# A change to a kernel

A Trainium2 kernel in raw Bass. Each change is traced through the code before it is run; then its result is given, and at the end why.

## The inputs

The reference program's inputs, by name, type and shape:

~~~text
L0_attn_x: float32 [1, 2048, 128]
L0_attn_ln_g: float32 [128]
L0_attn_ln_b: float32 [128]
L0_attn_w1_w: float32 [128, 128]
L0_attn_w1_b: float32 [128]
L0_attn_v1_w: float32 [128, 128]
L0_attn_v1_b: float32 [128]
L0_attn_w2_w: float32 [128, 128]
L0_attn_w2_b: float32 [128]
L0_attn_conv_w: float32 [128, 1, 3]
L0_attn_A_log: float32 [128, 16]
L0_attn_D_skip: float32 [128]
L0_attn_W_dt: float32 [128, 128]
L0_attn_b_dt: float32 [128]
L0_attn_W_B: float32 [128, 16]
L0_attn_W_C: float32 [128, 16]
L0_ffn_Wr: float32 [128, 8]
L0_ffn_br: float32 [8]
L0_ffn_W1: float32 [8, 128, 512]
L0_ffn_b1: float32 [8, 512]
L0_ffn_W2: float32 [8, 512, 128]
L0_ffn_b2: float32 [8, 128]
L0_c: float32 [1, 128]
L0_wmod: float32 [128, 768]
L1_attn_Wq: float32 [128, 128]
L1_attn_bq: float32 [128]
L1_attn_Wk: float32 [128, 128]
L1_attn_bk: float32 [128]
L1_attn_Wv: float32 [128, 128]
L1_attn_bv: float32 [128]
L1_attn_Wo: float32 [128, 128]
L1_attn_bo: float32 [128]
L1_ffn_router_w: float32 [8, 128]
L1_ffn_w1: float32 [8, 128, 512]
L1_ffn_w2: float32 [8, 512, 128]
L1_c: float32 [1, 128]
L1_wmod: float32 [128, 768]
~~~

## The kernel

This version passes the check below. Parts that the changes do not touch are left out, as marked.

~~~python
from contextlib import ExitStack
import numpy as np
import concourse.bass as bass
from concourse import mybir
F32 = mybir.dt.float32
BF16 = mybir.dt.bfloat16
ALU = mybir.AluOpType
ACT = mybir.ActivationFunctionType
AX = mybir.AxisListType
D = 128
L = 2048
C = 512
NC = L // C
TILES = L // 128
TPC = C // 128
HALF = L // 2
NS = 16
UNS = 4
EPS = 1e-5
COLS = ["ln_g", "ln_b", "w1_b", "v1_b", "w2_b", "b_dt", "D_skip", "conv0", "conv1", "conv2",
        "c0", "c1", "bq", "bk", "bo", "part1", "part2"]
COL = {n: i for i, n in enumerate(COLS)}
A_LOG = len(COLS)
NCOLS = A_LOG + NS
MATS = ["mean", "ident", "w1", "v1", "w2", "W_dt", "W_BC", "WqT", "WkT", "WvT", "WoT", "group", "rotate", "bv_rows"]
FIRST_MATS = 4
MAT = {n: i for i, n in enumerate(MATS)}
SA, CA, GA, SB, CB, GB = range(6)
NE = 8
HC = 4
CAP = 308
REP = 128 // NE
EARLY = 2
ROUND_MMS = 5
ROUNDS = 8
I32 = mybir.dt.int32
NH = 16
HD = D // NH
UN = 4
KT = TILES
SCALE = float(HD) ** -0.5
THETA = 10000.0
TWO_MINUS_ONES = float(np.array([0xBF80BF80], np.uint32).view(np.float32)[0])
SHIFT = 2
GROUP = 3 * HD
VM = 32
SPAN = L // HD
STORES = NC + 1
STACK_LOADS = 5
def maxima_stream():
    found = []
    for step in range(KT):
        found += [(step, "scores", (step, c)) for c in range(NC)]
        if step and step % 4 == 0:
            found.append((step, "row", step // 4 - 1))
    found.append((KT, "row", KT // 4 - 1))
    return found
STREAM = maxima_stream()
SN = len(STREAM)
RING = 3
assert SN % RING == 2
SCORES = KT * NC
ROWS = KT // 4
AHEAD = 2
def build(nc, xT_in, cols_in, mats_in, wmod_in, bcsel_in, router_in, digits_in, cos_in, sin_in, zero_in, spread_in, moe_in, out):
    with ExitStack() as ctx:
        def sb(name, shape, dt=F32):
            return ctx.enter_context(nc.sbuf_tensor(name, shape, dt))
        def phase():
            inner = ExitStack()
            return inner, lambda name, shape, dt=F32: inner.enter_context(nc.sbuf_tensor(name, shape, dt))
        def sem(name):
            return ctx.enter_context(nc.semaphore(name))
        psum = ctx.enter_context(nc.psum_tensor("psum", [128, 8, C], F32))
        def banks(b, n):
            return psum[:, b:b + n, :].rearrange("p b c -> p (b c)")
# ... lines 77 to 91 left out
        ln_xc = sb("ln_xc", [128, L])
# ... lines 93 to 96 left out
        def col(name):
            return cols[:, COL[name]:COL[name] + 1]
        def mat(name):
            return mats[:, MAT[name], :]
        def modc(layer, j):
            return mod[:, 6 * layer + j:6 * layer + j + 1]
# ... lines 103 to 119 left out
        gates_dram = [nc.dram_tensor(f"gates_dram{n}", (NE, L), F32).ap() for n in range(2)]
        ident_b = sb("ident_b", [128, 128], BF16)
        tile_max = sb("tile_max", [128, KT, NC])
        row_max = sb("row_max", [128, 4, 4])
        max_parts = sb("max_parts", [128, 4, 4, SHIFT], BF16)
# ... lines 125 to 164 left out
        attn_scope, attn_sb = phase()
# ... lines 166 to 169 left out
        attn_scope, attn_sb = phase()
        probs = attn_sb("probs", [128, 4, L])
        qk_parts = [attn_sb(n, [128, 3, L], BF16) for n in ("q_parts", "k_parts")]
# ... lines 173 to 175 left out
        q_stack = attn_sb("q_stack", [128, UN, L], BF16)
        k_stack = attn_sb("k_stack", [128, UN, L], BF16)
        v_all = attn_sb("v_all", [128, KT, NH, HD + 1])
# ... lines 179 to 181 left out
        parts_dram = [nc.dram_tensor(n, (128, 3, L), BF16).ap() for n in ("q_dram", "k_dram")]
        o_dram = nc.dram_tensor("o_dram", (128, NC, C), F32).ap()
        sums_dram = nc.dram_tensor("sums_dram", (NH, NC, C), F32).ap()
# ... lines 185 to 204 left out
        ln_xn_ready = sem("ln_xn_ready")
# ... lines 206 to 250 left out
        parts_stored = sem("parts_stored")
        stack_step, stacks_clear = sem("stack_step"), sem("stacks_clear")
        stack_in = [sem(f"stack_in{u}") for u in range(UN)]
        av_ps, v_pad, v_all_ready, v_head_ready = sem("av_ps"), sem("v_pad"), sem("v_all_ready"), sem("v_head_ready")
        s1_ps, s1_read, row_copied, max_step, max_parts_ready = (sem(n) for n in ("s1_ps", "s1_read", "row_copied", "max_step", "max_parts_ready"))
        s2_ps, p_ready, pv_done, o_copied = (sem(n) for n in ("s2_ps", "p_ready", "pv_done", "o_copied"))
# ... lines 257 to 273 left out
        def c_bank(hf, k):
            return 2 if k == 0 else (6, 4)[hf]
        def chunk(t, c):
            return t[:, c * C:(c + 1) * C]
        def half(t, hf):
            return t[:, hf * HALF:(hf + 1) * HALF]
        @block.sync
        def _(sp):
            sp.dma_start(cols[:], cols_in).then_inc(params_in, 16)
            sp.dma_start(mats[:, :FIRST_MATS], mats_in[:, :FIRST_MATS]).then_inc(params_in, 16)
            sp.dma_start(bcsel_f[:], bcsel_in).then_inc(params_in, 16)
            for c in range(NC):
                sp.dma_start(chunk(xT, c), chunk(xT_in, c)).then_inc(x_in[c], 16)
# ... lines 287 to 300 left out
                def gates(e, k):
                    sp.dma_start(gate_bc[:, k, :], gates_dram[layer][bass.ds(e, 1)].rearrange("o t -> (o t)").partition_broadcast(128)).then_inc(m["gates_in"][k], 16)
# ... lines 303 to 326 left out
            def attention():
                sp.wait_ge(ln_in_ready, 3 * NC)
                sp.dma_start(cosT[:], cos_in).then_inc(tables_in, 16)
                sp.dma_start(sinT[:], sin_in).then_inc(tables_in, 16)
                sp.dma_start(spread_sums[:], spread_in).then_inc(tables_in, 16)
                for hf in range(2):
                    sp.wait_ge(lo_ready, 4 * hf + 4)
                    sp.wait_ge(mid_ready, 4 * hf + 4)
                    for j in range(2):
                        at = slice(hf * HALF, (hf + 1) * HALF)
                        sp.dma_start(parts_dram[j][:, :, at], qk_parts[j][:, :, at]).then_inc(parts_stored, 16)
                sp.wait_ge(parts_stored, 64)
                sp.wait_ge(stacks_clear, 1)
                def stack(h, u):
                    rows = bass.ds(h * HD, HD)
                    q, k = q_stack[:, u, :], k_stack[:, u, :]
                    sp.dma_start(q[0:SHIFT].bitcast(F32), zero_in).then_inc(stack_in[u], 16)
                    q_rows = parts_dram[0][rows].rearrange("i b t -> (i b) t").unsqueeze(0).to_broadcast([3, GROUP, L])
                    sp.dma_start(q[SHIFT:SHIFT + 3 * GROUP], q_rows).then_inc(stack_in[u], 16)
                    for a in range(3):
                        lo = SHIFT + a * GROUP
                        k_rows = parts_dram[1][rows, a, :].unsqueeze(1).to_broadcast([HD, 3, L])
                        sp.dma_start(k[lo:lo + GROUP], k_rows).then_inc(stack_in[u], 16)
                def store(u, sums_at, o_at):
                    sp.dma_start(sums_at, o_sb[HD:128:32, u % 2, :]).then_inc(o_stored[u % 2], 16)
                    for j in range(NC):
                        sp.dma_start(o_at(j), o_sb[32 * j:32 * j + HD, u % 2, :]).then_inc(o_stored[u % 2], 16)
                for u in range(UN):
                    stack(u, u)
                with sp.Fori(0, NH // UN - 1) as i:
                    for u in range(UN):
                        h = i * UN + u
                        sp.wait_ge(o_copied, h + 2)
                        store(u, sums_dram[bass.ds(h, 1)].rearrange("o j t -> (o j) t"), lambda j: o_dram[bass.ds(h * HD, HD), j, :])
                        sp.wait_ge(s2_ps, h * 2 * KT + 2 * KT)
                        stack(h + UN, u)
                for u in range(UN):
                    h = NH - UN + u
                    sp.wait_ge(o_copied, h + 2)
                    if u == 0:
                        for k in range(2):
                            sp.wait_ge(o_stored[k], 16 * STORES * (1 + h // 2))
                        sp.dma_start(sums[0:h * HD, :], sums_dram[0:h].rearrange("h j t -> (h j t)").rearrange("(p t) -> p t", t=SPAN)).then_inc(o_in, 16)
                        sp.dma_start(attnT[0:h * HD, :], o_dram[0:h * HD].rearrange("r j t -> r (j t)")).then_inc(o_in, 16)
                    at = slice(h * HD, (h + 1) * HD)
                    store(u, sums[at, :], lambda j: attnT[at, j * C:(j + 1) * C])
# ... lines 373 to 380 left out
        def _(pe):
# ... lines 382 to 418 left out
            def ssm_inputs():
                for c in range(NC):
                    pe.wait_ge(normed_ready, c + 1)
                    mm(psum[:, c, :], mat("w1"), chunk(normT, c), start=True, stop=True).then_inc(x1_ps, 1)
                    mm(psum[:, 4 + c, :], mat("v1"), chunk(normT, c), start=True, stop=True).then_inc(v_ps, 1)
                pe.wait_ge(mats_loaded, 16)
                for c in range(NC):
                    pe.wait_ge(x1_ready, c + 1)
                    pe.wait_ge(v_ready, c + 1)
                    pe.wait_ge(u_ready, c + 1)
                    mm(psum[:, c, :], mat("W_dt"), chunk(uT, c), start=True, stop=True).then_inc(dt_ps, 1)
                    mm(psum[:, 4 + c, :], mat("W_BC"), chunk(uT, c), start=True, stop=True).then_inc(bc_ps, 1)
# ... lines 431 to 437 left out
                def spread_b(hf, n, column):
                    pe.wait_ge(b_copied, n)
                    spread(0, hf, column, b_bc_ready)
                def spread_c(hf, n, k, column):
                    pe.wait_ge(g_ready, n + 1)
                    spread(c_bank(hf, k), hf, column + NS, c_bc_ready)
# ... lines 444 to 579 left out
            def attention():
# ... lines 581 to 584 left out
                def ring(hs, p):
                    before, heads_back = (p - RING, 0) if p >= RING else ((SN - 2, SN - 1, SN - 3)[p], 1)
                    _, kind, x = STREAM[before]
                    if kind == "row":
                        pe.wait_ge(row_copied, hs * ROWS + (x + 1 + ROWS * (1 - heads_back)))
                    else:
                        qt, c = x
                        pe.wait_ge(s1_read, hs * SCORES + (qt * NC + c + 1 + RING - SCORES * heads_back))
                    return psum[:, 4 + p % RING, :]
                def maxima(hs, u, p, turn=0):
                    step, kind, x = STREAM[p]
                    if p == 0:
                        pe.wait_ge(stack_in[u], turn * (16 * STACK_LOADS) + 16 * STACK_LOADS)
                    bank = ring(hs, p)
                    if kind == "scores":
                        qt, c = x
                        i = mm(bank, q_stack[:, u, qt * 128:(qt + 1) * 128], k_stack[:, u, c * C:(c + 1) * C], start=True, stop=True)
                    else:
                        pe.wait_ge(max_parts_ready, hs * 4 + (x + 1))
                        for j in range(4):
                            i = mm(bank[0:SHIFT, j * 128:(j + 1) * 128], max_parts[:, x, j, :], ident_b[:], start=True, stop=True)
                    i.then_inc(s1_ps, 1)
                def scores(h, u, t):
                    if t == 0:
                        pe.wait_ge(row_copied, h * ROWS + 2 * ROWS)
                    pe.wait_ge(p_ready, h * 2 * KT + (t + 1))
                    kt, b = t // 2, t % 2
                    for j in range(2):
                        at = b * HALF + j * C
                        i = mm(psum[:, 2 * b + j, :], k_stack[:, u, kt * 128:(kt + 1) * 128], q_stack[:, u, at:at + C], start=True, stop=True)
                    i.then_inc(s2_ps, 1)
                def values(h, u, kt):
                    if kt == 0:
                        pe.wait_ge(v_head_ready, h + 1)
                        pe.wait_ge(o_copied, h + 1)
                    pe.wait_ge(p_ready, h * 2 * KT + (2 * kt + 4))
                    for j in range(NC):
                        i = mm(psum[32 * j:32 * j + VM, 7, :], v_head[:, u, kt, :], probs[:, kt % 4, j * C:(j + 1) * C],
                               start=kt == 0, stop=kt == KT - 1)
                    i.then_inc(pv_done, 1)
                def head(h, u, turn, following=NH):
                    for kt in range(KT):
                        s = kt + AHEAD
                        mine = [(1, p) for p in range(SN) if STREAM[p][0] == s]
                        if s >= KT:
                            mine += [(2, p) for p in range(SN) if STREAM[p][0] == s - KT]
                        mine = [(d, p) for d, p in mine if d <= following]
                        def take(n):
                            for d, p in mine[:n]:
                                maxima(h + d, (u + d) % UN, p, turn + (u + d) // UN)
                            del mine[:n]
                        late = s == KT
                        scores(h, u, 2 * kt)
                        take(0 if late else 1)
                        scores(h, u, 2 * kt + 1)
                        take(0 if late else 1)
                        if kt:
                            values(h, u, kt - 1)
                        take(len(mine))
                    values(h, u, KT - 1)
                for p in range(SN):
                    maxima(0, 0, p)
                for p in range(SN):
                    if STREAM[p][0] < AHEAD:
                        maxima(1, 1, p)
# ... lines 650 to 654 left out
            def attention_out():
                pe.wait_ge(inv_ready, 1)
                pe.wait_ge(p_ready, 2 + 2 * KT * NH)
                for i in range(HD):
                    j = mm(banks(0, 4)[:, i * SPAN:(i + 1) * SPAN], spread_sums[:, i, :], sums[:], start=True, stop=True)
                    if (i + 1) * SPAN % C == 0:
                        j.then_inc(inv_ps, 1)
                pe.wait_ge(o_copied, 1 + NH)
                for c in range(NC):
                    pe.wait_ge(attn_ready, c + 1)
                    mm(psum[:, 4 + c, :], mat("WoT"), chunk(attnT, c), start=True, stop=True).then_inc(wo_ps, 1)
# ... lines 666 to 681 left out
        def _(act):
# ... lines 683 to 733 left out
            def ssm_scan():
                act.wait_ge(negA_ready, 1)
                for hf in range(2):
                    act.wait_ge(dt_ready, hf + 1)
                    with act.Fori(0, NS // UNS) as i:
                        for k in range(UNS):
                            n = i * UNS + (hf * NS + k)
                            act.wait_ge(b_bc_ready, n + 1)
                            act.wait_ge(dBu_ready, n + 1)
                            f(ssm_b[:, k % 2, :], banks(0, 2), ACT.Identity).then_inc(b_copied, 1)
                            act.wait_ge(scan_done, n + 1)
                            f(ssm_dA[:, k % 2, :], half(dtT, hf), ACT.Exp,
                              scale=negA[:, bass.ds(i * UNS + k, 1)]).then_inc(dA_ready, 1)
# ... lines 747 to 754 left out
            def route(layer):
                m = ms[layer]
                act.wait_ge(m["route_step"], 3)
                f(rt["prob"][:], rt["logit"][:], ACT.Exp).then_inc(m["exp_ready"], 1)
# ... lines 759 to 810 left out
            def attention():
                act.sem_inc(p_ready, 2)
                act.sem_inc(o_copied, 1)
                for k in range(2):
                    act.sem_inc(o_stored[k], 16 * STORES)
                def row(hs, u, p):
                    act.wait_ge(s1_ps, hs * SN + (p + 1))
                    x = STREAM[p][2]
                    f(q_stack[0:SHIFT, u, x * C:(x + 1) * C], psum[0:SHIFT, 4 + p % RING, :], ACT.Identity).then_inc(row_copied, 1)
                def head(h, u, turn, following=True):
                    for t in range(2 * KT):
                        kt, b = t // 2, t % 2
                        act.wait_ge(s2_ps, h * 2 * KT + (t + 1))
                        if b == 0:
                            act.wait_ge(pv_done, h * KT + (kt + 1))
                        f(probs[:, kt % 4, b * HALF:(b + 1) * HALF], banks(2 * b, 2), ACT.Exp, scale=SCALE).then_inc(p_ready, 1)
                        for p in range(SN):
                            at = 2 * (STREAM[p][0] - AHEAD) + (1 if STREAM[p][0] == KT else 2)
                            if following and STREAM[p][1] == "row" and t == at:
                                row(h + 1, (u + 1) % UN, p)
                    act.wait_ge(pv_done, h * KT + (KT + 4))
                    act.wait_ge(o_stored[u % 2], turn * (16 * STORES * UN // 2) + 16 * STORES * (u // 2 + 1))
                    f(o_sb[:, u % 2, :], psum[:, 7, :], ACT.Identity).then_inc(o_copied, 1)
                act.sem_inc(row_copied, ROWS)
                for p in range(SN):
                    if STREAM[p][1] == "row":
                        row(0, 0, p)
                with act.Fori(0, NH // UN - 1) as i:
                    for u in range(UN):
                        head(i * UN + u, u, i)
                for u in range(UN):
                    head(NH - UN + u, u, NH // UN - 1, following=u < UN - 1)
            def attention_out():
                for c in range(NC):
                    act.wait_ge(wo_ps, c + 1)
                    if c >= 2:
                        act.wait_ge(ln_in_ready, 3 * NC + c - 1)
                    f(proj_o[:, c % 2, :], psum[:, 4 + c, :], ACT.Identity, bias=gated_bo[:],
                      scale=modc(1, GA)).then_inc(wo_o_ready, 1)
# ... lines 850 to 865 left out
        def _(pool):
            g = nc.gpsimd
            def ssm_inputs():
                for hf in range(2):
                    pool.wait_ge(bc_r1_ready, hf + 1)
                    g.tensor_copy(half(bc_p2, hf), half(bc_r1, hf)).then_inc(bc_p2_ready, 1)
            def ssm_scan():
                for hf in range(2):
                    pool.wait_ge(dtu_ready, hf + 1)
                    with pool.Fori(0, NS // UNS) as i:
                        for k in range(UNS):
                            n = i * UNS + (hf * NS + k)
                            pool.wait_ge(b_copied, n + 1)
                            pool.wait_ge(scan_done, n + 1)
                            g.tensor_tensor(ssm_dBu[:, k % 2, :], half(dtuT, hf), ssm_b[:, k % 2, :], ALU.mult).then_inc(dBu_ready, 1)
            def experts(layer):
                m = ms[layer]
                def add(n, tb, gated_sem, value):
                    pool.wait_ge(gated_sem, value)
                    pool.wait_ge(m["acc_done"], n + 2)
                    g.tensor_tensor(chunk(moe_acc, tb), chunk(moe_acc, tb), gated[:, tb % 2, :],
                                    ALU.add).then_inc(m["acc_done"], 1)
                if layer == 0:
                    pool.sem_inc(m["acc_done"], 2 + NC)
                    for n in range(NC, EARLY * NC):
                        add(n, n % NC, early_gated, n + 1)
                else:
                    pool.sem_inc(m["acc_done"], 1)
                    pool.wait_ge(ln_in_ready, 2 * NC * (layer + 1))
                    g.memset(moe_acc[:], 0.0).then_inc(m["acc_done"], 1)
                with pool.Fori(0 if layer else 1, NE // 2) as i:
                    for k in range(2):
                        for tb in range(NC):
                            n = i * 2 * NC + (k * NC + tb)
                            add(n, tb, m["out_gated"], n + 3)
            def attention_inputs():
                pool.wait_ge(ln_in_ready, 3 * NC)
                pool.wait_ge(tables_in, 48)
                for m in range(2 * NC):
                    c, j = m // 2, m % 2
                    pool.wait_ge(qk_raw, m + 1)
                    if m >= 2:
                        pool.wait_ge(roped, m - 1)
                    g.tensor_tensor(rope_cos[:, m % 2, :], chunk(qkT[j], c), chunk(cosT, c), ALU.mult).then_inc(cos_ready, 1)
                for t in (q_stack, k_stack):
                    g.memset(t[:].bitcast(F32), 0.0).then_inc(stack_step, 1)
                pool.wait_ge(stack_step, 2)
                g.memset(k_stack[0:SHIFT].bitcast(F32), TWO_MINUS_ONES).then_inc(stacks_clear, 1)
                g.memset(v_head[:], 0.0).then_inc(v_pad, 1)
                g.memset(v_all[:, :, :, HD:HD + 1], 1.0).then_inc(v_pad, 1)
            def attention():
                pool.wait_ge(v_pad, 2)
                pool.wait_ge(v_all_ready, TILES)
                def head(h, u):
                    g.tensor_copy(v_head[:, u, :, 0:HD + 1], v_all[:, :, bass.ds(h, 1), :].rearrange("p k o d -> p k (o d)")).then_inc(v_head_ready, 1)
                for u in range(UN):
                    head(u, u)
                with pool.Fori(1, NH // UN) as i:
                    for u in range(UN):
                        pool.wait_ge(pv_done, i * (UN * KT) + (KT * (u - UN + 1) + 4))
                        head(i * UN + u, u)
            ssm_inputs()
# ... lines 928 to 933 left out
        def _(dve):
# ... lines 935 to 1060 left out
                def wide(t):
                    return t[:].unsqueeze(2).to_broadcast([128, TILES, NE])
                def each(t):
                    return t.unsqueeze(1).to_broadcast([128, TILES, NE])
# ... lines 1065 to 1106 left out
                    v.tensor_scalar(thr["add"][:], psum[:, 6, 0:1], -1.0, digit_size[:, at], ALU.add, ALU.mult).then_inc(m["thr_step"], 1)
# ... lines 1108 to 1155 left out
            def attention_inputs():
# ... lines 1157 to 1164 left out
                def rest(m):
                    c, j = m // 2, m % 2
                    if m >= 2:
                        dve.wait_ge(lo_ready, m - 1)
                    dve.wait_ge(hi_ready, m + 1)
                    dve.wait_ge(roped, m + 1)
                    v.tensor_tensor(qk_rest[:, m % 2, :], chunk(qkT[j], c), chunk(qk_parts[j][:, 0, :], c), ALU.subtract).then_inc(rest_ready, 1)
                def low(m):
                    c, j = m // 2, m % 2
                    dve.wait_ge(mid_ready, m + 1)
                    dve.wait_ge(rest_ready, m + 1)
                    v.tensor_tensor(chunk(qk_parts[j][:, 2, :], c), qk_rest[:, m % 2, :], chunk(qk_parts[j][:, 1, :], c), ALU.subtract).then_inc(lo_ready, 1)
# ... lines 1177 to 1183 left out
                dve.wait_ge(v_pad, 2)
                dve.wait_ge(mats_loaded, 16)
                bv = mat("bv_rows").rearrange("p (h d) -> p h d", h=NH)
                for t in range(TILES):
                    dve.wait_ge(av_ps, TPC * (t // TPC) + TPC)
                    src = psum[:, t // TPC, (t % TPC) * 128:(t % TPC + 1) * 128].rearrange("p (h d) -> p h d", h=NH)
                    v.tensor_tensor(v_all[:, t, :, 0:HD], src, bv, ALU.add).then_inc(v_all_ready, 1)
            def attention():
                dve.sem_inc(s1_read, RING)
                def head(hs, u):
                    for p in range(SN):
                        step, kind, x = STREAM[p]
                        if kind == "row":
                            continue
                        qt, c = x
                        dve.wait_ge(s1_ps, hs * SN + (p + 1))
                        v.tensor_reduce(tile_max[:, qt, c:c + 1], psum[:, 4 + p % RING, :], AX.X, ALU.max).then_inc(s1_read, 1)
                        if qt % 4 == 3 and c == NC - 1:
                            g = qt // 4
                            dve.wait_ge(s1_read, hs * SCORES + ((qt + 1) * NC + RING))
                            v.tensor_reduce(row_max[:, g, :], tile_max[:, 4 * g:4 * g + 4, :], AX.X, ALU.max).then_inc(max_step, 1)
                            dve.wait_ge(max_step, hs * 8 + (2 * g + 1))
                            v.tensor_copy(max_parts[:, g, :, 0], row_max[:, g, :]).then_inc(max_step, 1)
                            dve.wait_ge(max_step, hs * 8 + (2 * g + 2))
                            v.tensor_tensor(max_parts[:, g, :, 1], row_max[:, g, :], max_parts[:, g, :, 0], ALU.subtract).then_inc(max_parts_ready, 1)
                with dve.Fori(0, NH // UN) as i:
                    for u in range(UN):
                        head(i * UN + u, u)
                dve.wait_ge(o_in, 32)
                for k in range(2):
                    dve.wait_ge(o_stored[k], 16 * STORES * (1 + NH // 2))
                v.reciprocal(sums[:], sums[:]).then_inc(inv_ready, 1)
                for c in range(NC):
                    dve.wait_ge(inv_ps, c + 1)
                    v.tensor_tensor(chunk(attnT, c), chunk(attnT, c), psum[:, c, :], ALU.mult).then_inc(attn_ready, 1)
# ... lines 1219 to 1235 left out
def kernel(**inputs):
# ... lines 1237 to 1245 left out
    angles = np.tile(np.repeat(np.arange(L, dtype=np.float32)[:, None] * inv_freq[None, :], 2, axis=1), (1, NH)).T
# ... lines 1247 to 1274 left out
    arrays = {"xT_in": g["L0_attn_x"][0].T, "cols_in": cols, "mats_in": mats, "wmod_in": wmod, "bcsel_in": bcsel,
              "router_in": router, "digits_in": digit.astype(np.int32),
              "cos_in": np.cos(angles), "sin_in": np.sin(angles), "zero_in": np.zeros((SHIFT, L // 2), np.float32),
# ... lines 1278 to 1287 left out
    ins = {k: nc.dram_tensor(k, a.shape, mybir.dt.from_np(a.dtype), kind="ExternalInput").ap() for k, a in arrays.items()}
    moe_in = [[ins.pop(n) for n in e] for e in expert_arrays]
    out = nc.dram_tensor("outT", (128, L), F32, kind="ExternalOutput").ap()
# ... lines 1291 to 1294 left out
~~~

## The check

Each version is built for the chip and then run in the instruction-level simulator with its race detector on. The run must end, and the outputs must be finite and agree with the reference within bounds. A version can fail by a data race, a semaphore race, a deadlock, NaN or inf, wrong values, a read of memory that it has not written, or a refusal by the build. The simulator fills memory that was never written with NaN and refuses most reads of bytes that still belong to an earlier tile.

## Change 1, to the kernel above

~~~diff
--- before.py
+++ after.py
@@ -42,27 +42,31 @@
 THETA = 10000.0
 TWO_MINUS_ONES = float(np.array([0xBF80BF80], np.uint32).view(np.float32)[0])
 SHIFT = 2
-GROUP = 3 * HD
 VM = 32
 SPAN = L // HD
 STORES = NC + 1
-STACK_LOADS = 5
-def maxima_stream():
-    found = []
-    for step in range(KT):
-        found += [(step, "scores", (step, c)) for c in range(NC)]
-        if step and step % 4 == 0:
-            found.append((step, "row", step // 4 - 1))
-    found.append((KT, "row", KT // 4 - 1))
-    return found
-STREAM = maxima_stream()
-SN = len(STREAM)
+PAIRED = 3 * HD
+MAIN = 2 * PAIRED + 2 * HD
+EXT = 64
+STACK_LOADS = 14
+def maxima_order():
+    order = []
+    for hf in range(2):
+        for j in range(TPC):
+            for c in range(NC):
+                order += [(8 * hf + TPC * side + j, c, side) for side in range(2)]
+    return order
+MAXIMA = maxima_order()
+SN = len(MAXIMA)
 RING = 3
-assert SN % RING == 2
-SCORES = KT * NC
-ROWS = KT // 4
-AHEAD = 2
-def build(nc, xT_in, cols_in, mats_in, wmod_in, bcsel_in, router_in, digits_in, cos_in, sin_in, zero_in, spread_in, moe_in, out):
+LEAD = 4
+ROW0_AFTER = 10
+ENTRIES = 2 * KT + 2
+def entry(kt, hf, rows=True):
+    return 2 * kt + hf + (rows and kt > ROW0_AFTER)
+ROW0 = 2 * ROW0_AFTER + 2
+ROW1 = ENTRIES - 1
+def build(nc, xT_in, cols_in, mats_in, wmod_in, bcsel_in, router_in, digits_in, cos_in, sin_in, spread_in, moe_in, out):
     with ExitStack() as ctx:
         def sb(name, shape, dt=F32):
             return ctx.enter_context(nc.sbuf_tensor(name, shape, dt))
@@ -120,8 +124,9 @@
         gates_dram = [nc.dram_tensor(f"gates_dram{n}", (NE, L), F32).ap() for n in range(2)]
         ident_b = sb("ident_b", [128, 128], BF16)
         tile_max = sb("tile_max", [128, KT, NC])
-        row_max = sb("row_max", [128, 4, 4])
-        max_parts = sb("max_parts", [128, 4, 4, SHIFT], BF16)
+        row_max = sb("row_max", [128, KT, 1])
+        no_shift = sb("no_shift", [128, KT // 2, 1])
+        max_parts = sb("max_parts", [128, KT, SHIFT], BF16)
         gated_bo = sb("gated_bo", [128, 1])
         o_sb = sb("o_sb", [128, 2, C])
         sums = sb("sums", [128, SPAN])
@@ -173,13 +178,16 @@
         rope_cos = attn_sb("rope_cos", [128, 2, C])
         rope_sin = attn_sb("rope_sin", [128, 2, C])
         qk_rest = attn_sb("qk_rest", [128, 2, C])
-        q_stack = attn_sb("q_stack", [128, UN, L], BF16)
+        q_stack = attn_sb("q_stack", [128, UN, 2, HALF], BF16)
         k_stack = attn_sb("k_stack", [128, UN, L], BF16)
+        k_ext = [attn_sb("k_ext", [128, 2, L], BF16)[:],
+                 ln_xc[:].bitcast(BF16).rearrange("p (u t) -> p u t", u=2)]
         v_all = attn_sb("v_all", [128, KT, NH, HD + 1])
         v_head = attn_sb("v_head", [128, UN, KT, VM])
         attn_scope.close()
         attnT = h0T
-        parts_dram = [nc.dram_tensor(n, (128, 3, L), BF16).ap() for n in ("q_dram", "k_dram")]
+        q_dram = nc.dram_tensor("q_dram", (128, 3, 2, 2, C), BF16).ap()
+        k_dram = nc.dram_tensor("k_dram", (128, 3, L), BF16).ap()
         o_dram = nc.dram_tensor("o_dram", (128, NC, C), F32).ap()
         sums_dram = nc.dram_tensor("sums_dram", (NH, NC, C), F32).ap()
         params_in = sem("params_in")
@@ -249,10 +257,11 @@
         cos_ready, sin_ready, roped = sem("cos_ready"), sem("sin_ready"), sem("roped")
         hi_ready, rest_ready, mid_ready, lo_ready = (sem(n) for n in ("hi_ready", "rest_ready", "mid_ready", "lo_ready"))
         parts_stored = sem("parts_stored")
-        stack_step, stacks_clear = sem("stack_step"), sem("stacks_clear")
+        stack_zeroed, stacks_clear = sem("stack_zeroed"), sem("stacks_clear")
         stack_in = [sem(f"stack_in{u}") for u in range(UN)]
         av_ps, v_pad, v_all_ready, v_head_ready = sem("av_ps"), sem("v_pad"), sem("v_all_ready"), sem("v_head_ready")
-        s1_ps, s1_read, row_copied, max_step, max_parts_ready = (sem(n) for n in ("s1_ps", "s1_read", "row_copied", "max_step", "max_parts_ready"))
+        s1_ps, s1_read = sem("s1_ps"), sem("s1_read")
+        row_max_ready, max_hi_ready, max_parts_ready = (sem(n) for n in ("row_max_ready", "max_hi_ready", "max_parts_ready"))
         s2_ps, p_ready, pv_done, o_copied = (sem(n) for n in ("s2_ps", "p_ready", "pv_done", "o_copied"))
         o_stored = [sem(f"o_stored{k}") for k in range(2)]
         o_in, inv_ready, inv_ps = (sem(n) for n in ("o_in", "inv_ready", "inv_ps"))
@@ -277,6 +286,25 @@
             return t[:, c * C:(c + 1) * C]
         def half(t, hf):
             return t[:, hf * HALF:(hf + 1) * HALF]
+        def side_rows(side):
+            return slice(EXT * side, EXT * (side + 1))
+        def load_q(eng, h, u):
+            rows, stack = bass.ds(h * HD, HD), q_stack[:, u]
+            for side in range(2):
+                lo = EXT * side
+                every = q_dram[rows, :, side].rearrange("i b f t -> (i b) (f t)")
+                eng.dma_start(stack[lo:lo + 2 * PAIRED, 0, :], every.unsqueeze(0).to_broadcast([2, PAIRED, HALF])).then_inc(stack_in[u], 16)
+                eng.dma_start(stack[lo + 2 * PAIRED:lo + MAIN, 0, :], q_dram[rows, 0:2, side].rearrange("i b f t -> i b (f t)")).then_inc(stack_in[u], 16)
+                eng.dma_start(stack[lo + SHIFT:lo + SHIFT + HD, 1, :], q_dram[rows, 2, side].rearrange("i f t -> i (f t)")).then_inc(stack_in[u], 16)
+        def load_k(eng, h, u):
+            rows, stack, ext = bass.ds(h * HD, HD), k_stack[:, u, :], k_ext[u // 2][:, u % 2, :]
+            for side in range(2):
+                lo = EXT * side
+                for a in range(3):
+                    times = 3 if a < 2 else 2
+                    at = lo + a * PAIRED
+                    eng.dma_start(stack[at:at + times * HD], k_dram[rows, a, :].unsqueeze(1).to_broadcast([HD, times, L])).then_inc(stack_in[u], 16)
+                eng.dma_start(ext[lo + SHIFT:lo + SHIFT + HD], k_dram[rows, 2, :]).then_inc(stack_in[u], 16)
         @block.sync
         def _(sp):
             sp.dma_start(cols[:], cols_in).then_inc(params_in, 16)
@@ -332,34 +360,29 @@
                 for hf in range(2):
                     sp.wait_ge(lo_ready, 4 * hf + 4)
                     sp.wait_ge(mid_ready, 4 * hf + 4)
-                    for j in range(2):
-                        at = slice(hf * HALF, (hf + 1) * HALF)
-                        sp.dma_start(parts_dram[j][:, :, at], qk_parts[j][:, :, at]).then_inc(parts_stored, 16)
-                sp.wait_ge(parts_stored, 64)
-                sp.wait_ge(stacks_clear, 1)
-                def stack(h, u):
-                    rows = bass.ds(h * HD, HD)
-                    q, k = q_stack[:, u, :], k_stack[:, u, :]
-                    sp.dma_start(q[0:SHIFT].bitcast(F32), zero_in).then_inc(stack_in[u], 16)
-                    q_rows = parts_dram[0][rows].rearrange("i b t -> (i b) t").unsqueeze(0).to_broadcast([3, GROUP, L])
-                    sp.dma_start(q[SHIFT:SHIFT + 3 * GROUP], q_rows).then_inc(stack_in[u], 16)
-                    for a in range(3):
-                        lo = SHIFT + a * GROUP
-                        k_rows = parts_dram[1][rows, a, :].unsqueeze(1).to_broadcast([HD, 3, L])
-                        sp.dma_start(k[lo:lo + GROUP], k_rows).then_inc(stack_in[u], 16)
+                    at = slice(hf * HALF, (hf + 1) * HALF)
+                    for side in range(2):
+                        c = 2 * hf + side
+                        sp.dma_start(q_dram[:, :, side, hf, :], qk_parts[0][:, :, c * C:(c + 1) * C]).then_inc(parts_stored, 16)
+                    sp.dma_start(k_dram[:, :, at], qk_parts[1][:, :, at]).then_inc(parts_stored, 16)
+                sp.wait_ge(parts_stored, 96)
+                sp.wait_ge(stacks_clear, 4)
                 def store(u, sums_at, o_at):
                     sp.dma_start(sums_at, o_sb[HD:128:32, u % 2, :]).then_inc(o_stored[u % 2], 16)
                     for j in range(NC):
                         sp.dma_start(o_at(j), o_sb[32 * j:32 * j + HD, u % 2, :]).then_inc(o_stored[u % 2], 16)
-                for u in range(UN):
-                    stack(u, u)
+                load_q(sp, 0, 0)
+                for u in range(1, UN):
+                    load_q(sp, u, u)
+                    load_k(sp, u, u)
                 with sp.Fori(0, NH // UN - 1) as i:
                     for u in range(UN):
                         h = i * UN + u
                         sp.wait_ge(o_copied, h + 2)
                         store(u, sums_dram[bass.ds(h, 1)].rearrange("o j t -> (o j) t"), lambda j: o_dram[bass.ds(h * HD, HD), j, :])
-                        sp.wait_ge(s2_ps, h * 2 * KT + 2 * KT)
-                        stack(h + UN, u)
+                        sp.wait_ge(s2_ps, h * ENTRIES + ENTRIES + 1)
+                        load_q(sp, h + UN, u)
+                        load_k(sp, h + UN, u)
                 for u in range(UN):
                     h = NH - UN + u
                     sp.wait_ge(o_copied, h + 2)
@@ -582,71 +605,74 @@
                 pe.wait_ge(v_all_ready, TILES)
                 pe.wait_ge(sin_ready, 2 * NC)
                 pe.sem_inc(pv_done, 4)
-                def ring(hs, p):
-                    before, heads_back = (p - RING, 0) if p >= RING else ((SN - 2, SN - 1, SN - 3)[p], 1)
-                    _, kind, x = STREAM[before]
-                    if kind == "row":
-                        pe.wait_ge(row_copied, hs * ROWS + (x + 1 + ROWS * (1 - heads_back)))
+                def ring(hs, u, p):
+                    bank = (u + p) % RING
+                    if p >= RING:
+                        pe.wait_ge(s1_read, hs * SN + (SN + p - RING + 1))
                     else:
-                        qt, c = x
-                        pe.wait_ge(s1_read, hs * SCORES + (qt * NC + c + 1 + RING - SCORES * heads_back))
-                    return psum[:, 4 + p % RING, :]
+                        before = max(q for q in range(SN) if ((u - 1) % UN + q) % RING == bank)
+                        pe.wait_ge(s1_read, hs * SN + (before + 1))
+                    return psum[:, 4 + bank, :]
                 def maxima(hs, u, p, turn=0):
-                    step, kind, x = STREAM[p]
+                    qt, c, side = MAXIMA[p]
                     if p == 0:
                         pe.wait_ge(stack_in[u], turn * (16 * STACK_LOADS) + 16 * STACK_LOADS)
-                    bank = ring(hs, p)
-                    if kind == "scores":
-                        qt, c = x
-                        i = mm(bank, q_stack[:, u, qt * 128:(qt + 1) * 128], k_stack[:, u, c * C:(c + 1) * C], start=True, stop=True)
-                    else:
-                        pe.wait_ge(max_parts_ready, hs * 4 + (x + 1))
-                        for j in range(4):
-                            i = mm(bank[0:SHIFT, j * 128:(j + 1) * 128], max_parts[:, x, j, :], ident_b[:], start=True, stop=True)
-                    i.then_inc(s1_ps, 1)
-                def scores(h, u, t):
-                    if t == 0:
-                        pe.wait_ge(row_copied, h * ROWS + 2 * ROWS)
-                    pe.wait_ge(p_ready, h * 2 * KT + (t + 1))
-                    kt, b = t // 2, t % 2
-                    for j in range(2):
-                        at = b * HALF + j * C
-                        i = mm(psum[:, 2 * b + j, :], k_stack[:, u, kt * 128:(kt + 1) * 128], q_stack[:, u, at:at + C], start=True, stop=True)
+                    bank = ring(hs, u, p)
+                    at = qt // 8 * C + qt % TPC * 128
+                    mm(bank, q_stack[side_rows(side), u, 0, at:at + 128], k_stack[side_rows(side), u, c * C:(c + 1) * C],
+                       start=True, stop=True).then_inc(s1_ps, 1)
+                def row(hs, hf, g, slot):
+                    pe.wait_ge(max_parts_ready, hs * 2 + (hf + 3))
+                    pe.wait_ge(p_ready, g + 1)
+                    for j in range(8):
+                        side = j // TPC
+                        i = mm(psum[EXT * side:EXT * side + SHIFT, 2 * slot + side, j % TPC * 128:(j % TPC + 1) * 128],
+                               max_parts[:, 8 * hf + j, :], ident_b[:], start=True, stop=True)
                     i.then_inc(s2_ps, 1)
-                def values(h, u, kt):
+                def scores(u, kt, hf, slot, part, side):
+                    k = (k_stack[:, u, :], k_ext[u // 2][:, u % 2, :])[part]
+                    at = hf * C
+                    return mm(psum[:, 2 * slot + side, :], k[side_rows(side), kt * 128:(kt + 1) * 128],
+                              q_stack[side_rows(side), u, part, at:at + C], start=part == 0, stop=part == 1)
+                def values(h, u, kt, rows):
                     if kt == 0:
                         pe.wait_ge(v_head_ready, h + 1)
                         pe.wait_ge(o_copied, h + 1)
-                    pe.wait_ge(p_ready, h * 2 * KT + (2 * kt + 4))
+                    pe.wait_ge(p_ready, h * ENTRIES + (entry(kt, 1, rows) + 5))
                     for j in range(NC):
                         i = mm(psum[32 * j:32 * j + VM, 7, :], v_head[:, u, kt, :], probs[:, kt % 4, j * C:(j + 1) * C],
                                start=kt == 0, stop=kt == KT - 1)
                     i.then_inc(pv_done, 1)
                 def head(h, u, turn, following=NH):
+                    def ahead(e):
+                        d, q = (1, e + LEAD) if e + LEAD < 2 * KT else (2, e + LEAD - 2 * KT)
+                        if d > following:
+                            return [lambda: None] * 2
+                        return [lambda p=p: maxima(h + d, (u + d) % UN, p, turn + (u + d) // UN) for p in (2 * q, 2 * q + 1)]
                     for kt in range(KT):
-                        s = kt + AHEAD
-                        mine = [(1, p) for p in range(SN) if STREAM[p][0] == s]
-                        if s >= KT:
-                            mine += [(2, p) for p in range(SN) if STREAM[p][0] == s - KT]
-                        mine = [(d, p) for d, p in mine if d <= following]
-                        def take(n):
-                            for d, p in mine[:n]:
-                                maxima(h + d, (u + d) % UN, p, turn + (u + d) // UN)
-                            del mine[:n]
-                        late = s == KT
-                        scores(h, u, 2 * kt)
-                        take(0 if late else 1)
-                        scores(h, u, 2 * kt + 1)
-                        take(0 if late else 1)
+                        for hf in range(2):
+                            upper, lower = ahead(2 * kt + hf)
+                            upper()
+                            n = entry(kt, hf, following)
+                            pe.wait_ge(p_ready, h * ENTRIES + (n + 3))
+                            scores(u, kt, hf, n % 2, 0, 1)
+                            scores(u, kt, hf, n % 2, 0, 0)
+                            scores(u, kt, hf, n % 2, 1, 1)
+                            scores(u, kt, hf, n % 2, 1, 0).then_inc(s2_ps, 1)
+                            lower()
                         if kt:
-                            values(h, u, kt - 1)
-                        take(len(mine))
-                    values(h, u, KT - 1)
+                            values(h, u, kt - 1, following)
+                        if following and kt == ROW0_AFTER:
+                            row(h + 1, 0, h * ENTRIES + (2 + ROW0), ROW0 % 2)
+                    if following:
+                        row(h + 1, 1, h * ENTRIES + (2 + ROW1), ROW1 % 2)
+                    values(h, u, KT - 1, following)
                 for p in range(SN):
                     maxima(0, 0, p)
-                for p in range(SN):
-                    if STREAM[p][0] < AHEAD:
-                        maxima(1, 1, p)
+                for p in range(2 * LEAD):
+                    maxima(1, 1, p)
+                for hf in range(2):
+                    row(0, hf, hf, hf)
                 with pe.Fori(0, NH // UN - 1) as i:
                     for u in range(UN):
                         head(i * UN + u, u, i)
@@ -654,7 +680,7 @@
                     head(NH - UN + u, u, NH // UN - 1, following=UN - 1 - u)
             def attention_out():
                 pe.wait_ge(inv_ready, 1)
-                pe.wait_ge(p_ready, 2 + 2 * KT * NH)
+                pe.wait_ge(p_ready, 2 + 2 + ENTRIES * NH - 2)
                 for i in range(HD):
                     j = mm(banks(0, 4)[:, i * SPAN:(i + 1) * SPAN], spread_sums[:, i, :], sums[:], start=True, stop=True)
                     if (i + 1) * SPAN % C == 0:
@@ -813,28 +839,40 @@
                 act.sem_inc(o_copied, 1)
                 for k in range(2):
                     act.sem_inc(o_stored[k], 16 * STORES)
-                def row(hs, u, p):
-                    act.wait_ge(s1_ps, hs * SN + (p + 1))
-                    x = STREAM[p][2]
-                    f(q_stack[0:SHIFT, u, x * C:(x + 1) * C], psum[0:SHIFT, 4 + p % RING, :], ACT.Identity).then_inc(row_copied, 1)
+                act.wait_ge(parts_stored, 96)
+                act.wait_ge(stacks_clear, 4)
+                load_k(act, 0, 0)
+                def row(u, hf, g, slot):
+                    act.wait_ge(s2_ps, g + 1)
+                    for side in range(2):
+                        at = slice(EXT * side, EXT * side + SHIFT)
+                        i = f(q_stack[at, u, 1, hf * C:(hf + 1) * C], psum[at, 2 * slot + side, :], ACT.Identity)
+                    i.then_inc(p_ready, 1)
+                def exponentials(h, kt, hf, rows=True):
+                    n = entry(kt, hf, rows)
+                    slot = n % 2
+                    act.wait_ge(s2_ps, h * ENTRIES + (n + 3))
+                    if hf == 0:
+                        act.wait_ge(pv_done, h * KT + (kt + 1))
+                    f(probs[:, kt % 4, hf * HALF:(hf + 1) * HALF], banks(2 * slot, 2), ACT.Exp, scale=SCALE).then_inc(p_ready, 1)
                 def head(h, u, turn, following=True):
-                    for t in range(2 * KT):
-                        kt, b = t // 2, t % 2
-                        act.wait_ge(s2_ps, h * 2 * KT + (t + 1))
-                        if b == 0:
-                            act.wait_ge(pv_done, h * KT + (kt + 1))
-                        f(probs[:, kt % 4, b * HALF:(b + 1) * HALF], banks(2 * b, 2), ACT.Exp, scale=SCALE).then_inc(p_ready, 1)
-                        for p in range(SN):
-                            at = 2 * (STREAM[p][0] - AHEAD) + (1 if STREAM[p][0] == KT else 2)
-                            if following and STREAM[p][1] == "row" and t == at:
-                                row(h + 1, (u + 1) % UN, p)
+                    for kt in range(KT):
+                        for hf in range(2):
+                            if kt:
+                                exponentials(h, kt, hf, following)
+                        if following and kt == ROW0_AFTER:
+                            row((u + 1) % UN, 0, h * ENTRIES + (2 + ROW0), ROW0 % 2)
+                    if following:
+                        row((u + 1) % UN, 1, h * ENTRIES + (2 + ROW1), ROW1 % 2)
+                        for hf in range(2):
+                            exponentials(h + 1, 0, hf)
                     act.wait_ge(pv_done, h * KT + (KT + 4))
                     act.wait_ge(o_stored[u % 2], turn * (16 * STORES * UN // 2) + 16 * STORES * (u // 2 + 1))
                     f(o_sb[:, u % 2, :], psum[:, 7, :], ACT.Identity).then_inc(o_copied, 1)
-                act.sem_inc(row_copied, ROWS)
-                for p in range(SN):
-                    if STREAM[p][1] == "row":
-                        row(0, 0, p)
+                for hf in range(2):
+                    row(0, hf, hf, hf)
+                for hf in range(2):
+                    exponentials(0, 0, hf)
                 with act.Fori(0, NH // UN - 1) as i:
                     for u in range(UN):
                         head(i * UN + u, u, i)
@@ -907,23 +945,50 @@
                     if m >= 2:
                         pool.wait_ge(roped, m - 1)
                     g.tensor_tensor(rope_cos[:, m % 2, :], chunk(qkT[j], c), chunk(cosT, c), ALU.mult).then_inc(cos_ready, 1)
-                for t in (q_stack, k_stack):
-                    g.memset(t[:].bitcast(F32), 0.0).then_inc(stack_step, 1)
-                pool.wait_ge(stack_step, 2)
-                g.memset(k_stack[0:SHIFT].bitcast(F32), TWO_MINUS_ONES).then_inc(stacks_clear, 1)
+                pool.wait_ge(ln_xn_ready, 4 * NC)
+                for t in k_ext:
+                    g.memset(t.bitcast(F32), 0.0).then_inc(stack_zeroed, 1)
+                g.memset(q_stack[:, :, 1, :].bitcast(F32), 0.0).then_inc(stack_zeroed, 1)
+                for side in range(2):
+                    for n, t in enumerate(k_ext):
+                        pool.wait_ge(stack_zeroed, 3)
+                        if side or n:
+                            pool.wait_ge(stacks_clear, 2 * side + n)
+                        g.memset(t[EXT * side:EXT * side + SHIFT].bitcast(F32), TWO_MINUS_ONES).then_inc(stacks_clear, 1)
+                pool.wait_ge(stacks_clear, 4)
+                g.memset(no_shift[:], 0.0).then_inc(v_pad, 1)
                 g.memset(v_head[:], 0.0).then_inc(v_pad, 1)
                 g.memset(v_all[:, :, :, HD:HD + 1], 1.0).then_inc(v_pad, 1)
             def attention():
-                pool.wait_ge(v_pad, 2)
+                pool.wait_ge(v_pad, 3)
                 pool.wait_ge(v_all_ready, TILES)
-                def head(h, u):
+                def head_values(h, u):
                     g.tensor_copy(v_head[:, u, :, 0:HD + 1], v_all[:, :, bass.ds(h, 1), :].rearrange("p k o d -> p k (o d)")).then_inc(v_head_ready, 1)
+                def row_maxima(hs, hf):
+                    n = hs * 2 + (hf + 1)
+                    tiles = slice(8 * hf, 8 * hf + 8)
+                    pool.wait_ge(row_max_ready, n)
+                    if not (isinstance(hs, int) and hs == 0):
+                        pool.wait_ge(s2_ps, hs * ENTRIES + (2 - ENTRIES))
+                    g.tensor_tensor(max_parts[:, tiles, 0:1], row_max[:, tiles, :], no_shift[:], ALU.add).then_inc(max_hi_ready, 1)
+                    pool.wait_ge(max_hi_ready, n)
+                    g.tensor_tensor(max_parts[:, tiles, 1:2], row_max[:, tiles, :], max_parts[:, tiles, 0:1], ALU.subtract).then_inc(max_parts_ready, 1)
+                def head(h, u, more=True):
+                    for hf in range(2):
+                        row_maxima(h, hf)
+                    if more:
+                        if not isinstance(h, int) or h >= 2:
+                            pool.wait_ge(pv_done, h * KT + (4 - KT))
+                        head_values(h + 2, (u + 2) % UN)
+                for u in range(2):
+                    head_values(u, u)
                 for u in range(UN):
                     head(u, u)
-                with pool.Fori(1, NH // UN) as i:
+                with pool.Fori(1, NH // UN - 1) as i:
                     for u in range(UN):
-                        pool.wait_ge(pv_done, i * (UN * KT) + (KT * (u - UN + 1) + 4))
                         head(i * UN + u, u)
+                for u in range(UN):
+                    head(NH - UN + u, u, more=u < 2)
             ssm_inputs()
             ssm_scan()
             experts(0)
@@ -1181,7 +1246,7 @@
                         rest(m - 1)
                     if 0 <= m - 2:
                         low(m - 2)
-                dve.wait_ge(v_pad, 2)
+                dve.wait_ge(v_pad, 3)
                 dve.wait_ge(mats_loaded, 16)
                 bv = mat("bv_rows").rearrange("p (h d) -> p h d", h=NH)
                 for t in range(TILES):
@@ -1189,23 +1254,22 @@
                     src = psum[:, t // TPC, (t % TPC) * 128:(t % TPC + 1) * 128].rearrange("p (h d) -> p h d", h=NH)
                     v.tensor_tensor(v_all[:, t, :, 0:HD], src, bv, ALU.add).then_inc(v_all_ready, 1)
             def attention():
-                dve.sem_inc(s1_read, RING)
+                dve.sem_inc(s1_read, SN)
+                dve.sem_inc(max_parts_ready, 2)
+                def row_maxima(hs, hf):
+                    tiles = slice(8 * hf, 8 * hf + 8)
+                    dve.wait_ge(s1_read, hs * SN + (SN + SN // 2 * (hf + 1)))
+                    dve.wait_ge(max_parts_ready, hs * 2 + (hf + 1))
+                    v.tensor_reduce(row_max[:, tiles, 0], tile_max[:, tiles, :], AX.X, ALU.max).then_inc(row_max_ready, 1)
                 def head(hs, u):
                     for p in range(SN):
-                        step, kind, x = STREAM[p]
-                        if kind == "row":
-                            continue
-                        qt, c = x
+                        qt, c, _ = MAXIMA[p]
+                        bank = 4 + (u + p) % RING
                         dve.wait_ge(s1_ps, hs * SN + (p + 1))
-                        v.tensor_reduce(tile_max[:, qt, c:c + 1], psum[:, 4 + p % RING, :], AX.X, ALU.max).then_inc(s1_read, 1)
-                        if qt % 4 == 3 and c == NC - 1:
-                            g = qt // 4
-                            dve.wait_ge(s1_read, hs * SCORES + ((qt + 1) * NC + RING))
-                            v.tensor_reduce(row_max[:, g, :], tile_max[:, 4 * g:4 * g + 4, :], AX.X, ALU.max).then_inc(max_step, 1)
-                            dve.wait_ge(max_step, hs * 8 + (2 * g + 1))
-                            v.tensor_copy(max_parts[:, g, :, 0], row_max[:, g, :]).then_inc(max_step, 1)
-                            dve.wait_ge(max_step, hs * 8 + (2 * g + 2))
-                            v.tensor_tensor(max_parts[:, g, :, 1], row_max[:, g, :], max_parts[:, g, :, 0], ALU.subtract).then_inc(max_parts_ready, 1)
+                        v.tensor_reduce(tile_max[:, qt, c:c + 1], psum[:, bank, :], AX.X, ALU.max).then_inc(s1_read, 1)
+                        if p == SN // 2 + 1:
+                            row_maxima(hs, 0)
+                    row_maxima(hs, 1)
                 with dve.Fori(0, NH // UN) as i:
                     for u in range(UN):
                         head(i * UN + u, u)
@@ -1274,7 +1338,7 @@
         np.broadcast_to(g["L0_ffn_br"], (128, NE)), np.broadcast_to((2.0 ** shifts).astype(np.float32), (128, ROUNDS))], 1)
     arrays = {"xT_in": g["L0_attn_x"][0].T, "cols_in": cols, "mats_in": mats, "wmod_in": wmod, "bcsel_in": bcsel,
               "router_in": router, "digits_in": digit.astype(np.int32),
-              "cos_in": np.cos(angles), "sin_in": np.sin(angles), "zero_in": np.zeros((SHIFT, L // 2), np.float32),
+              "cos_in": np.cos(angles), "sin_in": np.sin(angles),
               "spread_in": spread}
     expert_arrays = [
         {"w1_0": g["L0_ffn_W1"], "w2_0": g["L0_ffn_W2"].reshape(NE, HC, 128, D).transpose(0, 2, 1, 3),
~~~

### Trace

1. Hunks in order.
   - Constants: PAIRED=24, MAIN=64, EXT=64, STACK_LOADS=14, MAXIMA with SN=64, RING=3, LEAD=4, ENTRIES=34, ROW0=22, ROW1=33. `zero_in` goes.
   - `row_max`, `max_parts` reshaped, `no_shift` new. `q_stack` becomes [128,4,2,1024]. `k_ext` is one new tensor plus a view of `ln_xc`. `q_dram`, `k_dram` replace `parts_dram`.
   - Semaphores: `row_copied`, `max_step`, `stack_step` go; `stack_zeroed`, `row_max_ready`, `max_hi_ready` come.
   - `load_q`, `load_k`; SP stores and reloads.
   - PE: `ring`, `maxima`, `row`, `scores`, `values`, `head`. ACT: `load_k` for head 0, rows, exponentials.
   - Pool: memsets, row-maximum split, V-head copies. DVE: maxima and row maxima. Host: `zero_in` gone.

2. Row layout. Each side owns 64 partitions. q part 0 takes 48 rows ((i b) twice) plus 16 rows (i, b=0..1). k takes 24 rows for a=0, 24 for a=1, 16 for a=2, each row i repeated over b. Products pair as (q_b, k_a), and the ninth pair (q_2, k_2) sits in part 1 at rows lo+2..lo+9. The total is 64 rows, so part 0 of `q_stack` and all of `k_stack` are written by DMA; the lost memset is not needed there. Part 1 is zeroed in `q_stack` and `k_ext`; rows 0:2 of each side in `k_ext` get -1. Every byte the matmuls read has a writer.

3. Load counts. `load_q` makes 3 DMAs per side, `load_k` 4, so 14 per slot, 224 per turn. Slot 0 in turn 0 gets 6 from SP and 8 from ACT; the wait is for 224, the full total, so no partial mixture can meet it. Turn 1 waits 448, and its loads start only after a wait on `s2_ps`. `parts_stored`: 3 stores per half, 6 in all, 96, matching both waiters.

4. q addressing. `q_dram[:, :, side, hf, :]` holds chunk c=2*hf+side. For qt=13 (hf 1, side 1, j 1), `at = 13//8*512 + 13%4*128 = 640`, which is f=1, column 128, giving token 1024+512+128=1664=13*128. Correct. Score banks 2*slot+side hold chunk 2*hf+side, and `banks(2*slot,2)` goes to probs at hf*HALF in token order.

5. Are maxima banks safe? PE uses 4+(u+p)%3, DVE the same formula. For u=1, p=0 the bank is 1 and the last earlier user is u=0, p=61 or so: `before` computes it. At the wrap u=3 to u=0, p=0 takes bank 0, last used by q=63; the wait is hs*64+64, and with the initial 64 this says all of head hs-1 was read. For p≥3 the wait is hs*64+64+p-2, exactly tile p-3. The Trainium skill says different row tiles must not write one bank at once; sides alternate, yet each bank reuse waits for a DVE read, so they are separated. In `scores`, side 1 and side 0 go to different banks, and each part-1 matmul shares the row tile of its part 0. Closed by `ring` and the `2 * slot + side` index.

6. Entry numbering. kt 0..10 gives n 0..21, row0 is 22, kt 11..15 gives 23..32, row1 is 33. With two starting rows the global index is G=2+34h+n, and since 34 is even the slot is n%2. PE waits `p_ready` ≥ G+1: initial 2 plus G-1 finished entries means entry G-2 is done. ACT waits `s2_ps` ≥ G+1. `values` waits 34h+n+5 = G+3, so entry G is done. The last head has no rows: n stops at 31. Total `p_ready` = 2+2+15*34+32 = 546 = `2 + 2 + ENTRIES * NH - 2`.

7. Does head h+1's first score run before its maximum row is in `q_stack`? At n=0 PE waits 34(h+1)+3, which proves index 34(h+1) done, but row1 is index 34(h+1)+1. However n=0 has hf=0, reading columns 0:512, written by row0, far earlier. n=1 waits one more, covering row1. At head 0: n=0 waits 3, index 0 (row 0) done; n=1 waits 4. ACT's `row` increments only on its second activation; the skill calls ScalarE strict FIFO, so the first one's result precedes it.

8. Is max_parts in time, without a cycle? At kt=10 PE has issued e=0..21, pairs 4..25, so p up to 51; DVE does `row_maxima(hs,0)` at p=33, after p 0..31 covered tiles 0..7. At the end e=27 has issued pair 31, so row1 is reachable. Pool's head h+1 waits `s2_ps` ≥ 34h+2, all of head h-1's entries, already issued while PE works in head h. It then needs pool's head h finished, which waits `pv_done` 16h-12, head h-2 complete. No cycle. At the start PE issues 64 + 8 maxima before `row(0,...)`; DVE's head-1 tiles wait only on `row_maxima(0,1)`, whose `max_parts_ready` ≥ 2 is met by the seed.

9. Buffer reuse in the maximum path. `row_max` rewrite waits 2hs+hf+1 with seed 2, meaning pool's second read for the previous head is done. `max_parts` rewrite waits 34hs-32, meaning row1 of hs-1 has been read. PE's 2hs+hf+3 counts the right pool increment; DVE's seed precedes `row_max_ready`, so the two sources are ordered. Operands: fp32 and bf16 SBUF tensors on Pool, no PSUM.

10. V heads. Copies: 0, 1, then h+2 for h=0..13, that is 16, in order. Slot (h+2)%4 was read by head h-2; `h * KT + (4 - KT)` with seed 4 means 16(h-1) done. Pool loop runs i=1,2, with 0..3 and 12..15 unrolled.

11. ACT order. Head h ends with row1, exponentials of head h+1 kt 0, then the `o_sb` copy. The exponential waits `pv_done` 16(h+1)+1, i.e. kt 12 of head h, and PE issues values(14) and values(15) without needing them. PE's values(h+1,0) waits `o_copied` h+2, but comes after the scores of kt 0 and 1, which need only those exponentials. No cycle.

12. SP reload waits 34h+35, index 34h+34 = n 32, the last score of head h; maxima on that slot were earlier on PE. The last four heads do not reload.

13. `ln_xc` as half of `k_ext`. Pool waits `ln_xn_ready` ≥ 4*NC=16. Its increments are left out. If attention's norm were the third, this wait would hang. Printed hints: `ln_in_ready` reaches 3*NC for attention and 4*NC for the second expert layer, while the first norm's input comes through `x_in`, and `ln_g` points to a further norm. That makes attention's the fourth and 16 consistent, though not proved. Later writes to `ln_xc` follow `attention_out`, after all scores.

14. Memsets on the -1 rows are chained 1, 2, 3, 4 on `stacks_clear`; `v_pad` is 3 in both places. Space grows by 8 KiB plus 32 bytes; the total cannot be formed.

15. Weighing: no printed line leads to a failure. The riskiest new access is the `ln_xc` alias, closed by `pool.wait_ge(ln_xn_ready, 4 * NC)` as far as visible; remaining doubt lies there and in the unseen space total. The forecast is a pass.

Verdict before the run: it passes the check (chance of passing: 80 in 100).

### Result

The version passed the check. It also gave the right result on a Trainium2 chip.

## Why change 1 passed

A near version deadlocked:

~~~text
DeadlockException: Deadlock detected!
simulate(): machine quiescent with 53 timeline(s) still parked — deadlock:
  core 0 I-10767: parked on SemWait { wait: SyncWait { sync_type: semaphore, id: 198, ant_name: Some("o_stored1"), wait_mode: sem_ge_imm, wait_value: Some(720), wait_reg: None }, receive_overhead_ns: 7 }
  core 0 I-536: parked on SemWait { wait: SyncWait { sync_type: semaphore, id: 196, ant_name: Some("o_copied"), wait_mode: sem_ge_imm, wait_value: Some(17), wait_reg: None }, receive_overhead_ns: 0 }
[cut]
~~~

From that version to this one:

~~~diff
--- before.py
+++ after.py
@@ -63,6 +63,6 @@
 ROW0_AFTER = 10
 ENTRIES = 2 * KT + 2
-def entry(kt, hf):
-    return 2 * kt + hf + (kt > ROW0_AFTER)
+def entry(kt, hf, rows=True):
+    return 2 * kt + hf + (rows and kt > ROW0_AFTER)
 ROW0 = 2 * ROW0_AFTER + 2
 ROW1 = ENTRIES - 1
@@ -630,15 +630,14 @@
                                max_parts[:, 8 * hf + j, :], ident_b[:], start=True, stop=True)
                     i.then_inc(s2_ps, 1)
-                def scores(h, u, kt, hf, part, side):
-                    slot = entry(kt, hf) % 2
+                def scores(u, kt, hf, slot, part, side):
                     k = (k_stack[:, u, :], k_ext[u // 2][:, u % 2, :])[part]
                     at = hf * C
                     return mm(psum[:, 2 * slot + side, :], k[side_rows(side), kt * 128:(kt + 1) * 128],
                               q_stack[side_rows(side), u, part, at:at + C], start=part == 0, stop=part == 1)
-                def values(h, u, kt):
+                def values(h, u, kt, rows):
                     if kt == 0:
                         pe.wait_ge(v_head_ready, h + 1)
                         pe.wait_ge(o_copied, h + 1)
-                    pe.wait_ge(p_ready, h * ENTRIES + (entry(kt, 1) + 5))
+                    pe.wait_ge(p_ready, h * ENTRIES + (entry(kt, 1, rows) + 5))
                     for j in range(NC):
                         i = mm(psum[32 * j:32 * j + VM, 7, :], v_head[:, u, kt, :], probs[:, kt % 4, j * C:(j + 1) * C],
@@ -655,17 +654,18 @@
                             upper, lower = ahead(2 * kt + hf)
                             upper()
-                            pe.wait_ge(p_ready, h * ENTRIES + (entry(kt, hf) + 3))
-                            scores(h, u, kt, hf, 0, 1)
-                            scores(h, u, kt, hf, 0, 0)
-                            scores(h, u, kt, hf, 1, 1)
-                            scores(h, u, kt, hf, 1, 0).then_inc(s2_ps, 1)
+                            n = entry(kt, hf, following)
+                            pe.wait_ge(p_ready, h * ENTRIES + (n + 3))
+                            scores(u, kt, hf, n % 2, 0, 1)
+                            scores(u, kt, hf, n % 2, 0, 0)
+                            scores(u, kt, hf, n % 2, 1, 1)
+                            scores(u, kt, hf, n % 2, 1, 0).then_inc(s2_ps, 1)
                             lower()
                         if kt:
-                            values(h, u, kt - 1)
+                            values(h, u, kt - 1, following)
                         if following and kt == ROW0_AFTER:
                             row(h + 1, 0, h * ENTRIES + (2 + ROW0), ROW0 % 2)
                     if following:
                         row(h + 1, 1, h * ENTRIES + (2 + ROW1), ROW1 % 2)
-                    values(h, u, KT - 1)
+                    values(h, u, KT - 1, following)
                 for p in range(SN):
                     maxima(0, 0, p)
@@ -849,7 +849,8 @@
                         i = f(q_stack[at, u, 1, hf * C:(hf + 1) * C], psum[at, 2 * slot + side, :], ACT.Identity)
                     i.then_inc(p_ready, 1)
-                def exponentials(h, kt, hf):
-                    slot = entry(kt, hf) % 2
-                    act.wait_ge(s2_ps, h * ENTRIES + (entry(kt, hf) + 3))
+                def exponentials(h, kt, hf, rows=True):
+                    n = entry(kt, hf, rows)
+                    slot = n % 2
+                    act.wait_ge(s2_ps, h * ENTRIES + (n + 3))
                     if hf == 0:
                         act.wait_ge(pv_done, h * KT + (kt + 1))
@@ -859,5 +860,5 @@
                         for hf in range(2):
                             if kt:
-                                exponentials(h, kt, hf)
+                                exponentials(h, kt, hf, following)
                         if following and kt == ROW0_AFTER:
                             row((u + 1) % UN, 0, h * ENTRIES + (2 + ROW0), ROW0 % 2)
~~~

The easiest place to break is the last head, called with `following=0` on PE and `False` on ACT. It issues no rows, so its entries are numbered 0 to 31 without a gap. `return 2 * kt + hf + (rows and kt > ROW0_AFTER)` keeps the waits equal to the increments that really come.

The near version added one whenever `kt > ROW0_AFTER`. In head 15 at kt 11, hf 0, n was 23. PE's wait of 510+26=536 on `p_ready` was still met: 2+2+510+22=536. PE then raised `s2_ps` to 2+510+23=535. ACT waited for 510+23+3=536, and PE's next score waited for `p_ready` 537, which only ACT could raise. Each waited on the other for ever.

The message fits. `o_copied` stays at 1+15=16, so a wait for 17 parks, likely SP's store of head 15. `o_stored1` lacks the last store, so DVE's 16*5*9=720 parks. The PE and ACT waits are not in the part shown; the pair comes from the code.

The deciding rule, from the code: an absolute wait may count only increments that are issued. Passing `following` through the scores, `values` and `exponentials` does that.

The trace in hindsight. The forecast was right. Step 6 decided it: it gave the last head no rows, stopped n at 31, and summed `p_ready` to 546, which is 2+2+15*34+32. It did not try the alternative in which the row is counted but not issued. Step 13 rested on left-out increments of `ln_xn_ready` and step 14 on a space total that could not be formed; the passing build and run settle that the wait for 16 is met and that the tensors fit.

To carry over. When a numbered stream of work shared by two engines gains an extra entry that some trips skip, with no increment in its place, recount the last trip on both sides: every wait value that counts this stream, and every slot parity, after the skipped entry must drop by one there per skipped entry.
